# A change to a kernel

A Trainium2 kernel in raw Bass. Each change is traced through the code before it is run; then its result is given, and at the end why.

## The inputs

The reference program's inputs, by name, type and shape:

~~~text
x: float32 [8, 100, 256]
ctx_512: float32 [8, 1444, 64]
L0_xattn_Wq: float32 [256, 256]
L0_xattn_Wkv_expand: float32 [512, 64]
L0_xattn_Wout: float32 [256, 256]
L0_ffn_router_w: float32 [8, 256]
L0_ffn_gate_up_proj: float32 [8, 256, 1024]
L0_ffn_down_proj: float32 [8, 512, 256]
L0_ffn_shared_gate_w: float32 [256, 512]
L0_ffn_shared_up_w: float32 [256, 512]
L0_ffn_shared_down_w: float32 [512, 256]
L1_xattn_Wq: float32 [2048, 256]
L1_xattn_w_kc_q: float32 [16, 128, 192]
L1_xattn_w_kc_kv: float32 [16, 128, 64]
L1_xattn_W_qr: float32 [16, 192, 64]
L1_xattn_W_kr: float32 [16, 64, 64]
L1_xattn_Wo: float32 [256, 2048]
L1_ffn_w_gate: float32 [1024, 256]
L1_ffn_w_up: float32 [1024, 256]
L1_ffn_w_down: float32 [256, 1024]
L1_ffn_ln_weight: float32 [1024]
~~~

## The kernel

This version passes the check below. Parts that the changes do not touch are left out, as marked.

~~~python
from contextlib import ExitStack
import concourse.bass as bass
from concourse import mybir
F32 = mybir.dt.float32
F32R = mybir.dt.float32r
BF16 = mybir.dt.bfloat16
I32 = mybir.dt.int32
ALU = mybir.AluOpType
ACT = mybir.ActivationFunctionType
AX = mybir.AxisListType
B, S, D = 8, 100, 256
T = B * S
HT = T // 2
DC = D // 128
LC, CD = 1444, 64
NH, HD = 16, 16
# ... lines 17 to 22 left out
KT = 12
KP = -(-LC // KT)
KL = LC - (KP - 1) * KT
GH = NH // 2
GQ = GH * S
MT = -(-NH * S // 128)
MN = 482
MSTART = (0, 481, 962)
# ... lines 31 to 52 stand in the diff
MASKED = -1e30
TR = 128
NT = NE + (T - NE) // TR
NTE = -(-T // TR)
EBUF, XBUF = 3, 3
PT_BUF = 5
# ... lines 59 to 66 left out
def added(j):
    return (KT - 1) * (j // KT) + max(j % KT, 1)
def max_bank(b, i):
    return 4 if b or (i > EARLY and i % 2) else 0
def groups_for(i):
    return (min(128 * (i + 1), NH * S) - 1) // HT + 1
def build(nc, x, ctx_in, wq0, wkv0, wout0, router, gate_up, down, sh_gate, sh_up, sh_down,
          wq1, kcq, kckv, wqr, wkr, wo1, fg, fu, fd, lnw, rope_q, rope_kc, rope_ks, out):
    with ExitStack() as ctx:
        def sem(name):
            return ctx.enter_context(nc.semaphore(name))
# ... lines 78 to 86 left out
        def place(name, shape, dt=F32):
            at = cursor[0]
            cursor[0] += size_of(shape, dt)
            assert cursor[0] <= total, (name, cursor[0])
            return nc.alloc_sbuf_tensor_at(name, shape, dt, offset=slab_at + at)
# ... lines 92 to 145 left out
        kv = [place(f"kv{i}", [KP, KT, CD]) for i in range(2)]
        craw = [place(f"craw{i}", [KP, KT, CD]) for i in range(2)]
        ropekc = place("ropekc", [KP, KT, CD])
        ropeks = place("ropeks", [KP, KT, CD])
# ... lines 150 to 153 left out
        acc = [place(f"acc{i}", [KP, 2, HT]) for i in range(2)]
# ... lines 155 to 163 left out
        end = place("end", [S, NE])
        before_t = place("before_t", [S, NT, NE])
        owner_f = place("owner_f", [S, NT])
        slot_f = place("slot_f", [S, B])
# ... lines 168 to 177 stand in the diff
        xnT = place("xnT", [128, DC, T])
        wqT = place("wqT", [128, DC, NG, 128])
        wkT = place("wkT", [CD, NG, 128])
# ... lines 181 to 202 left out
        vT = place("vT", [128, HT])
# ... lines 204 to 222 left out
        xs_dram = nc.dram_tensor("xs_scratch", [NT * TR, D], F32, kind="Internal").ap()
        ys_dram = nc.dram_tensor("ys_scratch", [NT * TR, D], F32, kind="Internal").ap()
        cursor[0] = after_stage
        khl = [place(f"khl{i}", [128, LC], F32R) for i in range(2)]
        kh1 = [place(f"kh1{i}", [CD + 1, LC], F32R) for i in range(2)]
        qh = [place(f"qh{i}", [128, NH * S], F32R) for i in range(2)]
        ql = [place(f"ql{i}", [CD + 1, NH * S], F32R) for i in range(2)]
        xyz = [place(f"xyz{i}", [128, 3, HG, S]) for i in range(2)]
        pt = [place(f"pt{i}", [KP, 2, HT]) for i in range(PT_BUF)]
# ... lines 232 to 243 left out
        ps = ctx.enter_context(nc.psum_tensor("ps", [128, 8, 512], F32))
# ... lines 245 to 287 left out
            sem("qbig_done"), sem("rope_done"), sem("q_done"), sem("q_hi"), sem("q_lo"))
        m_done, m_reduced, max_ready, m_turned, m_kept = sem("m_done"), sem("m_reduced"), sem("max_ready"), sem("m_turned"), sem("m_kept")
        max_row = [sem(f"max_row{i}") for i in range(2)]
# ... lines 291 to 298 stand in the diff
            sem("g_done"), sem("u_done"), sem("silu1_done"), sem("h1_part"), sem("h1_square"))
        varh_ready, rstdh_ready, hq_ready, hq_turned, hq_kept = (
            sem("varh_ready"), sem("rstdh_ready"), sem("hq_ready"), sem("hq_turned"), sem("hq_kept"))
# ... lines 302 to 330 left out
        def load_keys(sp, b):
            if b >= 2:
                sp.wait_ge(kv_ready, KT // 2 * (b - 1))
            c = craw[b % 2]
            sp.dma_start(c[0:KP - 1, :, :], ctx_in[b, 0:(KP - 1) * KT, :].rearrange("(p t) d -> p t d", t=KT)).then_inc(ld_craw[b % 2], 16)
            sp.dma_start(c[KP - 1:KP, 0:KL, :], ctx_in[b, (KP - 1) * KT:LC, :].rearrange("(p t) d -> p t d", t=KL)).then_inc(ld_craw[b % 2], 16)
# ... lines 337 to 342 stand in the diff
            sp.dma_start(wq_n[:, :, :], wq0.rearrange("(r p) d -> p r d", p=128)).then_inc(ld_w0, 16)
            sp.dma_start(wkv_n[:, :, :], wkv0.rearrange("(r p) d -> p r d", p=128)).then_inc(ld_w0, 16)
            sp.dma_start(wout_n[:, :, :], wout0.rearrange("(r p) d -> p r d", p=128)).then_inc(ld_w0, 16)
# ... lines 346 to 353 left out
            sp.dma_start(xs_dram.rearrange("(t p) d -> p t d", p=TR),
                         zero[:, :].unsqueeze(1).to_broadcast([TR, NT, D])).then_inc(xs_cleared, 16)
# ... lines 356 to 362 left out
            for dst, src in ((ropekc, rope_kc), (ropeks, rope_ks)):
                sp.dma_start(dst[0:KP - 1, :, :], src[0:(KP - 1) * KT, :].rearrange("(p t) d -> p t d", t=KT)).then_inc(ld_rk, 16)
                sp.dma_start(dst[KP - 1:KP, 0:KL, :], src[(KP - 1) * KT:LC, :].rearrange("(p t) d -> p t d", t=KL)).then_inc(ld_rk, 16)
# ... lines 366 to 383 left out
            sp.dma_start(lnw_b[:, :], lnw.rearrange("(a n) -> a n", a=1).to_broadcast([S, F1])).then_inc(ld_lnw, 16)
            for b in range(B):
# ... lines 386 to 391 left out
                    sp.dma_start(row[:, 128 * i0:128 * i0 + n * w].rearrange("a (i q) -> a i q", q=w),
                                 nmr[b % 2][i0:i0 + n, 0:w].bitcast(F32)).then_inc(max_row[b % 2], 16)
                if b + 2 < B:
# ... lines 395 to 400 stand in the diff
                sp.wait_ge(y_stored[i], 16 * B // 2)
        def rotate_keys(pool, step, b, j):
            c, k = craw[b % 2], kv[b % KV_BUF]
            h = CD // 2
            r, t = slice(0, key_rows(2 * j)), slice(2 * j, 2 * j + 2)
            if j == 0:
                pool.wait_ge(ld_craw[b % 2], 32 * (b // 2 + 1))
                if b >= KV_BUF:
                    pool.wait_ge(pv_done, PSLOTS * (b - KV_BUF + 1))
            nc.gpsimd.tensor_tensor(kcos[r, :, :], c[r, t, :], ropekc[r, t, :], ALU.mult)
            nc.gpsimd.tensor_tensor(ksin[r, :, 0:h], c[r, t, h:CD], ropeks[r, t, 0:h], ALU.mult)
            step(nc.gpsimd.tensor_tensor(ksin[r, :, h:CD], c[r, t, 0:h], ropeks[r, t, h:CD], ALU.mult))
            nc.gpsimd.tensor_tensor(k[r, t, :], kcos[r, :, :], ksin[r, :, :], ALU.add).then_inc(kv_ready, 1)
            pool.wait_ge(kv_ready, KT // 2 * b + j + 1)
        def add_weights(pool, j):
            q, t = j // KT, j % KT
# ... lines 417 to 419 left out
            r, total = slice(0, key_rows(t)), acc[q % 2]
            if t == 1 and q >= 2:
                pool.wait_ge(sums_done, q - 1)
            if t > 1:
                pool.wait_ge(p_added, (KT - 1) * q + t - 1)
            before = pt[(j - 1) % PT_BUF] if t == 1 else total
            nc.gpsimd.tensor_tensor(total[r, :, :], before[r, :, :], pt[j % PT_BUF][r, :, :], ALU.add).then_inc(p_added, 1)
# ... lines 427 to 433 left out
        def _(pool):
            steps = [0]
            def step(ins):
                steps[0] += 1
                ins.then_inc(pool_step, 1)
                pool.wait_ge(pool_step, steps[0])
# ... lines 440 to 472 left out
            for i in range(B + 2):
                if i < B:
                    pool.wait_ge(s0_max, i + 1)
                    nc.gpsimd.tensor_tensor(sm[i % 2][:, :, :], sm[i % 2][:, :, :],
                                            mx0[i % 2][:, :].unsqueeze(2).to_broadcast([S, NH, S]),
# ... lines 478 to 489 left out
            for i in range(3):
                if i:
                    for j in range(KT // 2):
# ... lines 493 to 505 left out
            for i in range(2):
                step(nc.gpsimd.memset(nm3[:, :, :], 0.0))
                nc.gpsimd.memset(kh1[i][CD:CD + 1, :].bitcast(F32), 1.0).then_inc(tails_set, 1)
                pool.wait_ge(tails_set, i + 1)
            for b in range(B):
                for s in range(SLOTS):
                    if s % 2:
                        add_weights(pool, PSLOTS * b + s // 2)
                    if b and s == X4_SLOT:
                        norm_x4(pool, power, b - 1)
                    if b and s == H_NORM_SLOT:
                        norm_h(pool, power, b - 1)
                    if b + 2 < B and s in ROTATE_SLOT:
                        rotate_keys(pool, step, b + 2, ROTATE_SLOT.index(s))
# ... lines 520 to 522 left out
        def _(pe):
            mm, turn = nc.tensor.matmul, nc.tensor.transpose
# ... lines 525 to 566 left out
            for n in range(2):
                pe.wait_ge(w_kept, 8 + 2 * n)
                for g in range(NG):
                    o = proj_bank()
                    for c in range(DC):
                        last = mm(o[:, 0:HT], wqT[:, c, g, :], xnT[:, c, HT * n:HT * n + HT], start=c == 0, stop=c == DC - 1)
# ... lines 573 to 575 left out
                    mm(o[:, 0:HT], wkT[:, g, :], ctx0T[:, HT * n:HT * n + HT], start=True, stop=True).then_inc(proj_done, 1)
                    job += 1
            for b in range(B):
                o = proj_bank()
                mm(o[0:S, 0:D], ctx0T[:, S * b:S * b + S], wvT[:, :], start=True, stop=True).then_inc(proj_done, 1)
# ... lines 581 to 627 left out
            def qb_head(h):
                if h == 0:
                    pe.wait_ge(ld_st2, 32)
                for c in range(DC):
                    last = mm(ps[:, h % 4, QB * c:QB * c + QB], wq1_n[:, h, 128 * c:128 * c + 128], kcq_n[:, h, :],
# ... lines 633 to 638 left out
            for step in range(B + 3):
                if step < B:
# ... lines 641 to 646 left out
                    tok = slice(S * b, S * b + S)
                    for g in range(NG):
                        for i in range(HG):
                            p = slice(HS * i, HS * i + HS)
                            last = mm(ps[0:S, i, S * g:S * g + S], qT[p, g, tok], kT[p, g, tok], start=True, stop=True)
                    last.then_inc(s0_done, 1)
                if 1 <= step <= B:
                    b = step - 1
                    pe.wait_ge(s0_exp, b + 1)
                    for half in range(2):
                        if half == 1:
                            pe.wait_ge(p0_kept_a, b + 1)
                        elif b:
# ... lines 660 to 675 left out
                    for i in range(HG):
                        for g in range(NG):
                            h = HG * g + i
                            last = mm(ps[HS * i:HS * i + HS, 6, S * g:S * g + S], vaug[:, b, h, :],
# ... lines 680 to 695 left out
                if 2 <= step <= B + 1:
# ... lines 697 to 700 left out
                    for c in range(DC):
                        last = mm(ps[0:S, 7, 0:D], oT[:, c, :], woutT[:, c, :], start=c == 0, stop=c == DC - 1)
# ... lines 703 to 716 left out
            def rank_tokens():
# ... lines 718 to 720 left out
                mm(ps[0:S, 7, ROUTE_AT:ROUTE_AT + B * NE], tri[:, :], flat, start=True, stop=False)
                for d in range(1, B):
                    mm(ps[0:S, 7, ROUTE_AT + NE * d:ROUTE_AT + NE * B], ones[0:S, 0:1].to_broadcast([S, S]),
                       flat[:, 0:NE * (B - d)], start=False, stop=d == B - 1)
                for b in range(B):
                    last = mm(ps[0:S, 7, TOTAL_AT:TOTAL_AT + NE], ones[0:S, 0:1].to_broadcast([S, S]), eq[:, b, :],
# ... lines 727 to 729 left out
            for k in range(2 * FM):
# ... lines 731 to 733 left out
                for a, done in ((0, sg_done), (1, su_done)):
                    for c in range(DC):
                        last = mm(ps[:, 2 * (k % 2) + a, 0:HT], sgu[:, c, a, 128 * m:128 * m + 128],
                                  xnT[:, c, HT * n:HT * n + HT], start=c == 0, stop=c == DC - 1)
# ... lines 738 to 740 left out
            for b in range(B):
# ... lines 742 to 744 left out
                for m in range(FM):
                    last = mm(ps[0:S, 4 + b % 2, 0:D], hs[:, m, S * b:S * b + S], sdn[:, m, :],
# ... lines 747 to 757 left out
            def expert_in(t, a):
# ... lines 759 to 765 left out
                for m in range(FM):
                    for c in range(DC):
                        last = mm(ps[:, 2 * (t % 2) + a, TR * m:TR * m + TR],
# ... lines 769 to 771 left out
            def expert_out(t):
# ... lines 773 to 777 left out
                for m in range(FM):
                    last = mm(ps[:, 6 + t % 2, 0:D], hT[t % 2][:, m, :], edn[t % EBUF][:, m, :], start=m == 0, stop=m == FM - 1)
# ... lines 780 to 811 left out
            def q_big(b, g):
# ... lines 813 to 816 left out
                for i in range(HG):
                    h = HG * g + i
                    for c in range(DC):
                        mm(ps[:, 4, S * i:S * i + S], wqb[:, c, h, 0:128], x3T[:, c, :], start=c == 0, stop=c == DC - 1)
                for i in range(HG // 2):
                    h = HG * g + 2 * i
                    for c in range(DC):
                        last = mm(ps[:, 5, S * i:S * i + S], wqt[:, c, h:h + 2, :].rearrange("p h q -> p (h q)"),
                                  x3T[:, c, :], start=c == 0, stop=c == DC - 1)
                last.then_inc(qbig_done, 1)
            def q_latent(b, g):
                k = NG * b + g
                pe.wait_ge(rope_done, k + 1)
                if k:
                    pe.wait_ge(q_lo, k)
                if g == 2 and b >= 2:
                    pe.wait_ge(x3_ready, b - 1)
                for i in range(0, HG, 2):
                    for j in range(3):
                        for a in range(2):
                            last = mm(ps[CD * a:CD * a + CD, 6, S * (i // 2):S * (i // 2) + S], amat[:, HG * g + i + a, j, :],
                                      xyz[k % 2][:, j, i + a, :], start=j == 0, stop=j == 2)
                last.then_inc(q_done, 1)
            def turn_keys(b, j):
                pe.wait_ge(kv_ready, KT // 2 * b + 2 * j + 2)
# ... lines 842 to 848 stand in the diff
                                ident[0:key_rows(t), 0:key_rows(t)])
                last.then_inc(k_turned, 1)
            def max_tile(b, i):
                k = MT * b + i
                if i == 0:
                    pe.wait_ge(k_kept, 3 * (b + 1))
                if i == 0 or b == 0:
                    pe.wait_ge(q_lo, NG * b + (groups_for(i) if b == 0 and i < EARLY else NG))
# ... lines 857 to 869 stand in the diff
                turn(ps[0:MT, 6, 0:128], nmx[b % 2][:, :], ident[:, :]).then_inc(m_turned, 1)
            def scores(k):
                b, c, t = k // SLOTS, k % SLOTS // LANE + PAIRS * (k % 2), k // 2 % KT
# ... lines 873 to 876 left out
                keys = slice(key_start(t), key_start(t) + key_rows(t))
                for lhs, rhs, first in ((khl[b % 2], qh[b % 2], True), (kh1[b % 2], ql[b % 2], False)):
                    last = mm(ps[0:key_rows(t), k % 2, 0:HT], lhs[:, keys], rhs[:, HT * c:HT * c + HT],
                              start=first, stop=not first)
                last.then_inc(s_done, 1)
            def values(j):
# ... lines 883 to 889 stand in the diff
                              start=t == 0, stop=t == KT - 1)
                last.then_inc(pv_done, 1)
# ... lines 892 to 898 stand in the diff
                    last = mm(ps[CD * a:CD * a + CD, 7, 0:HT], ones[0:KP, :], acc[q % 2][:, a, :], start=True, stop=True)
                last.then_inc(sums_done, 1)
            def attention_out(b):
                pe.wait_ge(c_ready, PAIRS * (b + 1))
                if b + 2 < B:
                    pe.wait_ge(q_lo, NG * (b + 2) + 2)
                for h in range(GH):
                    last = mm(ps[0:S, 6, 0:D], ct[:, S * h:S * h + S], bmat[:, h, :], start=h == 0, stop=h == GH - 1)
                last.then_inc(o_done, 1)
            def maxima_read(b, s):
                if b + 2 < B:
                    pe.wait_ge(m_reduced, 3 * (MT * (b + 2) + sum(x < s for x in M_SLOT)))
            def turn_xq(b):
                pe.wait_ge(xq_ready, b + 1)
                maxima_read(b, XQ_SLOT)
# ... lines 914 to 917 left out
            def gate_and_up(b, half):
                maxima_read(b, GU_SLOT[half])
                if half:
                    pe.wait_ge(h1_part, 2 * b + 1)
                else:
                    pe.wait_ge(xq_kept, b + 1)
                    pe.wait_ge(x3_ready, b + 1)
                    for n in range(2):
                        for c in range(DC):
                            last = mm(ps[0:S, 5 + n, :], xqT[:, c, :], wgT[:, c, 512 * n:512 * n + 512],
                                      start=c == 0, stop=c == DC - 1)
                    last.then_inc(g_done, 1)
                for c in range(DC):
                    last = mm(ps[0:S, 4, :], xqT[:, c, :], wuT[:, c, 512 * half:512 * half + 512],
                              start=c == 0, stop=c == DC - 1)
                last.then_inc(u_done, 1)
            def turn_hq(b):
                pe.wait_ge(hq_ready, b + 1)
                maxima_read(b, HQ_SLOT)
# ... lines 937 to 940 left out
            def ffn_down(b):
                pe.wait_ge(hq_kept, b + 1)
                maxima_read(b, DOWN_SLOT)
                for f in range(FC):
                    last = mm(ps[0:S, 5, 0:D], hqT[:, f, :], wdT[:, f, :], start=f == 0, stop=f == FC - 1)
                last.then_inc(down1_done, 1)
            def feed_forward_read(b, s):
                if s > XQ_SLOT:
                    pe.wait_ge(xq_kept, b + 1)
                if s > GU_SLOT[1]:
                    pe.wait_ge(h1_part, 2 * b + 2)
                if s > HQ_SLOT:
                    pe.wait_ge(hq_kept, b + 1)
                if s > DOWN_SLOT:
# ... lines 955 to 961 left out
            q_latent(0, 0)
# ... lines 963 to 966 left out
            q_latent(0, 1)
# ... lines 968 to 970 left out
            q_latent(0, 2)
            max_tile(0, 3)
            q_latent(0, 3)
# ... lines 974 to 976 left out
            for b in range(B):
                pe.wait_ge(m_kept, b + 1)
                if b >= 2:
                    pe.wait_ge(y_ready, b - 1)
# ... lines 981 to 997 stand in the diff
                        if s == OUT_SLOT:
                            attention_out(b - 1)
                        if s == XQ_SLOT:
                            turn_xq(b - 1)
                        if s in GU_SLOT:
                            gate_and_up(b - 1, GU_SLOT.index(s))
                        if s == HQ_SLOT:
                            turn_hq(b - 1)
                        if s == DOWN_SLOT:
                            ffn_down(b - 1)
                    if b + 1 < B:
                        if s in M_SLOT:
                            if b:
                                feed_forward_read(b - 1, s)
# ... lines 1012 to 1018 stand in the diff
            gate_and_up(B - 1, 0)
            gate_and_up(B - 1, 1)
            pe.wait_ge(h1_part, 2 * B)
# ... lines 1022 to 1024 left out
        def _(act):
            def keep(dst, src, **more):
                return nc.scalar.activation(dst, src, ACT.Copy, **more)
            act.wait_ge(set_up, SET_UP)
            for n in range(10):
                act.wait_ge(w_turned, n + 1)
                o = ps[:, 4 + n % 4, :]
                if n == 0:
                    last = keep(wqT[:, :, :, :].rearrange("p c g (i s) -> p (c g i) s", s=HS)[:, :, 0:HD],
                                o.rearrange("p (j d) -> p j d", d=HD))
                elif n == 1:
                    keep(wkT[:, :, :].rearrange("p g (i s) -> p (g i) s", s=HS)[:, :, 0:HD],
                         o[0:CD, 0:D].rearrange("p (j d) -> p j d", d=HD))
                    last = keep(wvT[:, :], o[0:CD, D:2 * D])
                elif n == 2:
                    last = keep(woutT[:, :, :].rearrange("p c n -> p (c n)"), o)
                elif n in (3, 4):
                    last = keep(ctx0T[:, HT * (n - 3):HT * (n - 2)], o[0:CD, 0:HT])
                elif n == 5:
                    last = keep(routerT[:, :, :].rearrange("p c e -> p (c e)"), o[:, 0:DC * NE])
                else:
                    j = n - 6
                    last = keep(xnT[:, :, 2 * S * j:2 * S * (j + 1)], o[:, 0:2 * DC * S].rearrange("p (c q) -> p c q", c=DC))
                last.then_inc(w_kept, 1)
            for job in range(0, 24, 2):
                act.wait_ge(proj_done, job + 1)
                o = ps[:, job % 4, :]
                if job < 16:
                    last = keep(qT[:, job // 2 % NG, HT * (job // 8):HT * (job // 8 + 1)], o[:, 0:HT])
                else:
                    last = keep(vaug[:, job - 16, :, 0:HD], o[0:S, 0:D].rearrange("p (h d) -> p h d", d=HD))
                last.then_inc(proj_kept_a, 1)
            for j in range(2):
                act.wait_ge(st_turned, j + 1)
                keep(wkrT[:, 8 * j:8 * j + 8, :].rearrange("p h d -> p (h d)"), ps[0:RD, 4 + j, :]).then_inc(st_kept, 1)
            for i in range(ST1):
# ... lines 1061 to 1064 left out
                if i < 8:
                    t = o[0:RD, 0:2 * QB].rearrange("p (a q) -> p a q", a=2)
                    l, h = lxyz[i % 2], QB // 2
                    keep(l[:, :, 0, :], t[:, :, 0:128])
                    keep(l[:, :, 1, 0:h], t[:, :, h:QB])
                    keep(l[:, :, 1, h:128], t[:, :, 0:128 - h])
                    keep(l[:, :, 2, 0:RD], t[:, :, 128:QB])
                    last = keep(l[:, :, 2, RD:128], t[:, :, 128 - h:QB - h])
                else:
                    last = keep(woT[i % 2][:, :, :].rearrange("p a n -> p (a n)"), o)
                last.then_inc(st_kept, 1)
            for step in range(B + 3):
                if 1 <= step <= B:
# ... lines 1078 to 1081 left out
                    keep(pT[:, 0:8, :].rearrange("p (a j) q -> p a (j q)", a=2), ps[0:S, 4:6, 0:HT]).then_inc(p0_kept_a, 1)
# ... lines 1083 to 1086 left out
                if 1 <= step <= B:
# ... lines 1088 to 1090 left out
                    keep(wqb[:, :, h, :], o[:, :, 0:128])
                    keep(wqt[:, :, h, :], o[:, :, 128:QB]).then_inc(qb_kept_a, 1)
                if 1 <= step <= B:
# ... lines 1094 to 1096 left out
                    keep(vT[:, :], ps[:, 6, 0:HT]).then_inc(vT_kept, 1)
                if 2 <= step <= B + 1:
                    act.wait_ge(o0_turned, step - 1)
                    keep(oT[:, :, :].rearrange("p c q -> p (c q)"), ps[:, 4, 0:DC * S]).then_inc(o0_kept, 1)
                if step >= 3:
# ... lines 1102 to 1104 left out
                    keep(xnT[:, :, S * b:S * b + S], o).then_inc(xn2_kept, 1)
            act.wait_ge(top_ready, 1)
            nc.scalar.activation(gatev[:, :], top[:, :], ACT.Sigmoid).then_inc(gate_ready, 1)
            for k in range(2 * FM):
# ... lines 1109 to 1111 left out
                nc.scalar.activation(sg[k % 2][:, 0:HT], ps[:, 2 * (k % 2), 0:HT], ACT.Silu).then_inc(sh_silu, 1)
            def keep_slots(t):
# ... lines 1114 to 1116 left out
                keep(xsT[t % 2][:, :, :].rearrange("p c q -> p (c q)"), ps[:, 4 + t % 2, 0:DC * TR]).then_inc(xsT_kept, 1)
            def keep_out(t):
# ... lines 1119 to 1121 left out
                keep(ysb[t % 2][:, :], ps[:, 6 + t % 2, 0:D]).then_inc(ys_kept, 1)
# ... lines 1123 to 1135 left out
            for n in range(6):
# ... lines 1137 to 1139 left out
                if i < 2:
                    last = keep((wgT, wuT)[i][:, half, :], o)
                else:
                    last = keep(wdT[:, 4 * half:4 * half + 4, :].rearrange("p f n -> p (f n)"), o)
                last.then_inc(fq_kept, 1)
            def keep_x3(b):
                act.wait_ge(x3_turned, b + 1)
                keep(x3T[:, :, :].rearrange("p c q -> p (c q)"), ps[:, 4, 0:DC * S]).then_inc(x3_kept, 1)
            def keep_q(b, g):
                k = NG * b + g
                act.wait_ge(q_done, k + 1)
                if g == 0 and b >= 2:
                    act.wait_ge(s_done, SLOTS * (b - 1))
                for p in (0, CD):
                    own = qh[b % 2][p:p + CD, HT * g:HT * g + HT].rearrange("p (i a q) -> p i a q", a=2, q=S)
                    for a in range(2):
                        last = nc.scalar.activation(own[:, :, a, :],
                                                    ps[CD * a:CD * a + CD, 6, 0:2 * S].rearrange("p (i q) -> p i q", q=S), ACT.Copy)
                last.then_inc(q_hi, 1)
            def keep_keys(b, j):
# ... lines 1160 to 1164 left out
                keep(kh1[b % 2][0:CD, k0:k0 + n], ps[0:CD, 7, 0:n])
                keep(khl[b % 2][CD:128, k0:k0 + n], ps[0:CD, 7, 0:n]).then_inc(k_hi, 1)
            def keep_max(b):
                act.wait_ge(m_turned, b + 1)
# ... lines 1169 to 1179 stand in the diff
                keep(xqT[:, :, :].rearrange("p c q -> p (c q)"), o[:, 0:DC * S]).then_inc(xq_kept, 1)
            def silu_gate(b):
                act.wait_ge(g_done, b + 1)
                if b:
# ... lines 1184 to 1189 left out
            def turn_hq(b):
                act.wait_ge(hq_turned, b + 1)
                o = ps[:, 4, :].bitcast(BF16)
                keep(hqT[:, :, :].rearrange("p f q -> p (f q)"), o[:, 0:FC * S]).then_inc(hq_kept, 1)
# ... lines 1194 to 1196 left out
            keep_q(0, 0)
            keep_keys(0, 2)
            for g in range(1, NG):
                keep_q(0, g)
            keep_max(0)
            for b in range(B):
                for s in range(SLOTS):
# ... lines 1204 to 1206 left out
                    if j >= PT_BUF and k % 2 == 0:
                        act.wait_ge(pv_done, j - PT_BUF + 1)
                        act.wait_ge(p_added, added(j - PT_BUF))
                    rows = key_rows(j % KT)
                    nc.scalar.activation(pt[j % PT_BUF][0:rows, k % 2, :], ps[0:rows, k % 2, 0:HT], ACT.Exp).then_inc(p_ready, 1)
                    if b + 1 < B:
                        if s == X_SLOT:
# ... lines 1214 to 1223 stand in the diff
                        if s == GU_SLOT[0]:
                            silu_gate(b - 1)
                        if s == SQ_SLOT:
                            square_h(b - 1)
                        if s == HQ_SLOT:
# ... lines 1229 to 1235 stand in the diff
            turn_hq(B - 1)
        @block.vector
        def _(dve):
            steps = [0]
            tt, ts, stt = nc.vector.tensor_tensor, nc.vector.tensor_scalar, nc.vector.scalar_tensor_tensor
            def step(ins):
                steps[0] += 1
                ins.then_inc(dve_step, 1)
                dve.wait_ge(dve_step, steps[0])
# ... lines 1245 to 1254 left out
            for b in range(B):
                ts(xn[:, b, :], x_sb[:, b, :], mv[:, b, 0:1], rstd[:, b:b + 1], ALU.subtract, ALU.mult).then_inc(xn_ready, 1)
            for job in range(1, 24, 2):
                dve.wait_ge(proj_done, job + 1)
                o = ps[:, job % 4, :]
                if job < 16:
                    last = nc.vector.tensor_copy(kT[:, job // 2 % NG, HT * (job // 8):HT * (job // 8 + 1)], o[:, 0:HT])
# ... lines 1262 to 1272 left out
            for s in range(B + 3):
                if s < B:
# ... lines 1275 to 1278 left out
                    tt(m[:, :, :].rearrange("p (i g) k -> p i g k", i=HG),
                       ps[0:S, 0:HG, 0:HT].rearrange("p i (g k) -> p i g k", g=NG),
                       mask[:, :].unsqueeze(1).unsqueeze(1).to_broadcast([S, HG, NG, S]), ALU.add).then_inc(s0_masked, 1)
                    dve.wait_ge(s0_masked, s + 1)
                    nc.vector.tensor_reduce(mx0[s % 2][:, :], m[:, :, :], AX.X, ALU.max).then_inc(s0_max, 1)
                if 1 <= s <= B:
# ... lines 1285 to 1288 left out
                    nc.vector.tensor_copy(pT[:, 8:16, :].rearrange("p (a j) q -> p a (j q)", a=2), ps[0:S, 4:6, 0:HT])\
# ... lines 1290 to 1295 left out
                if 2 <= s <= B + 1:
                    b = s - 2
                    dve.wait_ge(out0_done, b + 1)
                    tt(x_sb[:, b, :], x_sb[:, b, :], ps[0:S, 7, 0:D], ALU.add).then_inc(x1_ready, 1)
# ... lines 1300 to 1304 left out
                    ts(xn[:, b, :], x_sb[:, b, :], mv[:, b, 0:1], rstd[:, b:b + 1], ALU.subtract, ALU.mult).then_inc(xn2_ready, 1)
                if 1 <= s <= B:
# ... lines 1307 to 1311 left out
                    step(nc.vector.reciprocal(rec0[:, :], o[:, :, HD]))
                    tt(ao[:, :].rearrange("p (h d) -> p h d", d=HD), o[:, :, 0:HD],
                       rec0[:, :].unsqueeze(2).to_broadcast([S, NH, HD]), ALU.mult).then_inc(ao_ready, 1)
            dve.wait_ge(logits_done, 1)
            lg = ps[0:S, 6, LG_AT:LG_AT + B * NE].rearrange("p (b e) -> p b e", e=NE)
            def over(v):
                return v.unsqueeze(2).to_broadcast([S, B, NE])
            nc.vector.tensor_reduce(top[:, :], lg, AX.X, ALU.max).then_inc(top_ready, 1)
            dve.wait_ge(top_ready, 1)
            step(tt(eq[:, :, :], lg, over(top[:, :]), ALU.is_equal))
            step(tt(cand[:, :, :], eq[:, :, :], order[:, :].unsqueeze(1).to_broadcast([S, B, NE]), ALU.mult))
            step(nc.vector.tensor_reduce(pick[:, :], cand[:, :, :], AX.X, ALU.max))
            tt(eq[:, :, :], cand[:, :, :], over(pick[:, :]), ALU.is_equal).then_inc(oh_ready, 1)
            dve.wait_ge(gate_ready, 1)
            for b in range(B):
                ts(xn[:, b, :], xn[:, b, :], gatev[:, b:b + 1], None, ALU.mult)
# ... lines 1328 to 1330 left out
            step(tt(over_n[:, :, :], total.unsqueeze(2).to_broadcast([S, NE, NTE]),
                    step_j[:, :].unsqueeze(1).to_broadcast([S, NE, NTE]), ALU.is_gt))
            step(nc.vector.tensor_reduce(need[:, :], over_n[:, :, :], AX.X, ALU.add))
            step(tt(begin_part[:, :, :], need[:, :].unsqueeze(1).to_broadcast([S, NE, NE]), ahead[:, :, :], ALU.mult))
            step(nc.vector.tensor_reduce(begin[:, :], begin_part[:, :, :], AX.X, ALU.add))
            step(tt(cand[:, :, :], rank, begin[:, :].unsqueeze(1).to_broadcast([S, B, NE]), ALU.add))
            step(tt(cand[:, :, :], cand[:, :, :], eq[:, :, :], ALU.mult))
            step(nc.vector.tensor_reduce(slot_f[:, :], cand[:, :, :], AX.X, ALU.add))
            nc.vector.tensor_copy(slot[:, :], slot_f[:, :]).then_inc(slot_ready, 1)
            step(stt(end[:, :], need[:, :], float(TR), begin[:, :], ALU.mult, ALU.add))
            step(tt(before_t[:, :, :], end[:, :].unsqueeze(1).to_broadcast([S, NT, NE]),
                    step_t[:, :].unsqueeze(2).to_broadcast([S, NT, NE]), ALU.is_le))
# ... lines 1343 to 1348 left out
            def quantise_weight(i):
                dve.wait_ge(w_mean, i + 1)
                step(ts(wmean[:, i:i + 1], wsum[:, i:i + 1], 1.0 / (F1 * D), Q_EPS, ALU.mult, ALU.max))
                step(nc.vector.reciprocal(winv[:, i:i + 1], wmean[:, i:i + 1]))
                step(ts(fw[:, :], fw[:, :], winv[:, i:i + 1], 1.0, ALU.mult, ALU.min))
                step(ts(fw[:, :], fw[:, :], -1.0, ROUND, ALU.max, ALU.add))
                ts(fq[i][:, :], fw[:, :], ROUND, None, ALU.subtract).then_inc(w_scaled, 1)
            for k in range(2 * FM):
# ... lines 1357 to 1359 left out
                tt(hs[:, m, HT * n:HT * n + HT], sg[k % 2][:, 0:HT], ps[:, 2 * (k % 2) + 1, 0:HT], ALU.mult).then_inc(hs_ready, 1)
# ... lines 1361 to 1365 left out
            for b in range(B):
                dve.wait_ge(sd_done, b + 1)
                tt(x_sb[:, b, :], x_sb[:, b, :], ps[0:S, 4 + b % 2, 0:D], ALU.add).then_inc(x_shared, 1)
            for t in range(NT):
# ... lines 1370 to 1373 left out
                tt(hT[t % 2][:, :, :].rearrange("p m q -> p (m q)"), sg[t % 2][:, :], ps[:, 2 * (t % 2) + 1, :], ALU.mult)\
# ... lines 1375 to 1381 left out
            for b in range(B):
                tt(x_sb[:, b, :], x_sb[:, b, :], xn[:, b, :], ALU.add).then_inc(x2_ready, 1)
# ... lines 1384 to 1391 left out
            def norm_x3(b):
                if b:
                    dve.wait_ge(x3_turned, b)
                ts(xn3[:, :], x_sb[:, b, :], mv[:, b, 0:1], rstd[:, b:b + 1], ALU.subtract, ALU.mult).then_inc(xn3_ready, 1)
            def rope(b, g):
# ... lines 1397 to 1401 left out
                for j in range(2):
                    tt(o[:, j, :, :], ps[:, 4, 0:HT].rearrange("p (i q) -> p i q", i=HG),
                       ropeq[:, j, :].unsqueeze(1).to_broadcast([128, HG, S]), ALU.mult)
                for j in range(2):
                    for a in range(2):
                        last = tt(o[CD * j:CD * j + CD, 2, a:HG:2, :],
                                  ps[CD * a:CD * a + CD, 5, 0:HT // 2].rearrange("p (i q) -> p i q", i=HG // 2),
                                  ropeq[CD * a:CD * a + CD, 2 + j, :].unsqueeze(1).to_broadcast([CD, HG // 2, S]), ALU.mult)
                last.then_inc(rope_done, 1)
            def low_q(b, g):
                k = NG * b + g
                cols = slice(HT * g, HT * g + HT)
                dve.wait_ge(q_hi, k + 1)
                for a in range(2):
                    low = ql[b % 2][0:CD, cols].rearrange("p (i a q) -> p i a q", a=2, q=S)[:, :, a, :]
                    high = qh[b % 2][CD * a:CD * a + CD, cols].rearrange("p (i a q) -> p i a q", a=2, q=S)[:, :, a, :]
                    last = tt(low, ps[CD * a:CD * a + CD, 6, 0:2 * S].rearrange("p (i q) -> p i q", q=S), high.bitcast(F32), ALU.subtract)
                last.then_inc(q_lo, 1)
            def reduce_max(b, i):
# ... lines 1421 to 1423 left out
                for n in range(3):
                    dve.wait_ge(m_done, 3 * (MT * b + i) + n + 1)
                    nc.vector.tensor_reduce(nm3[0:w, i, n:n + 1], ps[0:w, max_bank(b, i) + n, 0:MN], AX.X, ALU.max)\
                      .then_inc(m_reduced, 1)
            def join_max(b):
                dve.wait_ge(m_reduced, 3 * MT * (b + 1))
# ... lines 1430 to 1432 left out
            def low_keys(b, j):
                dve.wait_ge(k_hi, 3 * b + j + 1)
                k0 = key_start(4 * j)
# ... lines 1436 to 1449 stand in the diff
                dve.wait_ge(x3_ready, b + 1)
                step(nc.vector.bn_stats(stats4[:, :], x_sb[:, b, :]))
                step(nc.vector.bn_aggr(mv4[:, :], stats4[:, :]))
                ts(veps4[:, :], mv4[:, 1:2], LN_EPS, None, ALU.add).then_inc(var4_ready, 1)
            def quantise_x(b):
# ... lines 1455 to 1458 left out
                step(ts(xn4[:, :], x_sb[:, b, :], mv4[:, 0:1], rstd4[:, 0:1], ALU.subtract, ALU.mult))
                step(nc.vector.tensor_reduce(qsc[:, 4:5], xn4[:, :], AX.X, ALU.max, apply_absolute_value=True))
                step(ts(qsc[:, 4:5], qsc[:, 4:5], Q_EPS, None, ALU.max))
                step(nc.vector.reciprocal(qsc[:, 5:6], qsc[:, 4:5]))
                step(ts(qsc[:, 5:6], qsc[:, 5:6], Q_MAX, None, ALU.mult))
                step(ts(xn4[:, :], xn4[:, :], qsc[:, 5:6], ROUND, ALU.mult, ALU.add))
                ts(qsc[:, 2:3], qsc[:, 4:5], 1.0 / Q_MAX, wmean[0:S, 0:1], ALU.mult, ALU.mult)
                ts(qsc[:, 3:4], qsc[:, 4:5], 1.0 / Q_MAX, wmean[0:S, 1:2], ALU.mult, ALU.mult)
                ts(xq[:, :], xn4[:, :], ROUND, Q_MAX, ALU.subtract, ALU.min).then_inc(xq_ready, 1)
            def hidden(b, half):
                dve.wait_ge(silu1_done, b + 1)
                dve.wait_ge(u_done, 2 * b + half + 1)
                cols = slice(512 * half, 512 * half + 512)
                stt(h1[:, cols], ps[0:S, 4, :], qsc[:, 3:4], sg1[:, cols], ALU.mult, ALU.mult).then_inc(h1_part, 1)
            def hidden_norm(b):
                dve.wait_ge(h1_square, b + 1)
                ts(vh[:, :], ssq[:, 0:1], 1.0 / F1, RMS_EPS, ALU.mult, ALU.add).then_inc(varh_ready, 1)
            def quantise_h(b, part):
                if part == 0:
                    dve.wait_ge(rstdh_ready, b + 1)
                    step(stt(h1[:, :], h1[:, :], rstdh[:, 0:1], lnw_b[:, :], ALU.mult, ALU.mult))
                elif part == 1:
                    step(nc.vector.tensor_reduce(qsc[:, 6:7], h1[:, :], AX.X, ALU.max, apply_absolute_value=True))
                    step(ts(qsc[:, 6:7], qsc[:, 6:7], Q_EPS, None, ALU.max))
                    step(nc.vector.reciprocal(qsc[:, 7:8], qsc[:, 6:7]))
                    step(ts(qsc[:, 7:8], qsc[:, 7:8], Q_MAX, None, ALU.mult))
                    step(ts(qsc[:, 0:1], qsc[:, 6:7], 1.0 / Q_MAX, wmean[0:S, 2:3], ALU.mult, ALU.mult))
                elif part == 2:
                    step(ts(h1[:, :], h1[:, :], qsc[:, 7:8], ROUND, ALU.mult, ALU.add))
# ... lines 1488 to 1491 left out
            def result(b):
# ... lines 1493 to 1495 left out
                stt(y[b % 2][:, :], ps[0:S, 5, 0:D], qsc[:, 0:1], x_sb[:, b, :], ALU.mult, ALU.add).then_inc(y_ready, 1)
# ... lines 1497 to 1503 left out
            low_q(0, 0)
# ... lines 1505 to 1508 left out
            low_q(0, 1)
# ... lines 1510 to 1512 left out
            low_q(0, 2)
            reduce_max(0, 3)
            low_q(0, 3)
            for i in range(EARLY, MT):
                reduce_max(0, i)
            join_max(0)
# ... lines 1519 to 1537 stand in the diff
                        if s == SQ_SLOT:
                            hidden_norm(b - 1)
                        if s in QH_SLOT:
                            quantise_h(b - 1, QH_SLOT.index(s))
                        if s == DOWN_SLOT:
                            result(b - 1)
                    if b + 1 < B and s in M_SLOT:
                        reduce_max(b + 1, M_SLOT.index(s))
                        if s == M_SLOT[-1]:
# ... lines 1547 to 1552 stand in the diff
            hidden(B - 1, 0)
            hidden(B - 1, 1)
            hidden_norm(B - 1)
            for part in range(4):
                quantise_h(B - 1, part)
            result(B - 1)
def rope_tables():
    import numpy as np
    def table(length, dim):
        inv = (np.float32(1.0) / np.power(np.float32(10000.0), np.arange(0, dim, 2, dtype=np.float32) / np.float32(dim))).astype(np.float32)
        f = np.arange(length, dtype=np.float32)[:, None] * inv[None, :]
# ... lines 1564 to 1579 left out
def kernel(**inputs):
# ... lines 1581 to 1587 left out
    for name in _INS + list(tables):
        a = _np.ascontiguousarray(tables[name] if name in tables else inputs[name])
        arrays[f"in_{name}_dram"] = a
        args.append(nc.dram_tensor(f"in_{name}_dram", a.shape, _mybir.dt.from_np(a.dtype), kind="ExternalInput").ap())
    args.append(nc.dram_tensor("out_0_dram", (B, S, D), F32, kind="ExternalOutput").ap())
# ... lines 1593 to 1595 left out
~~~

## The check

Each version is built for the chip and then run in the instruction-level simulator with its race detector on. The run must end, and the outputs must be finite and agree with the reference within bounds. A version can fail by a data race, a semaphore race, a deadlock, NaN or inf, wrong values, a read of memory that it has not written, or a refusal by the build. The simulator fills memory that was never written with NaN and refuses most reads of bytes that still belong to an earlier tile.

## Change 1, to the kernel above

~~~diff
--- before.py
+++ after.py
@@ -31,22 +31,24 @@
 F1 = 1024
 FC = F1 // 128
 SLOTS = NG * KT
-LAG = 3
+PHASE = 4
 PSLOTS = SLOTS // 2
 LANE = 2 * KT
 PAIRS = NG // 2
-KEEP_AT, SUM_AT, DIVIDE_AT = 3, 5, 7
+SUM_AT, COPY_AT, INVERT_AT, DIVIDE_AT = 3, 4, 7, 11
+RP, RN = 16, HT // 16
 X_SLOT = 0
-KEY_SLOT = (9, 10, 12)
-BIG_SLOT = (1, 4, 7, 10)
-LAT_SLOT = (4, 7, 10, 12)
-M_SLOT = (14, 18, 22, 24, 26, 28, 30, 32, 34, 36, 37, 39, 40)
-MX_SLOT = 42
-OUT_SLOT = 9
-XQ_SLOT, GU_SLOT = 17, (19, 21)
-SQ_SLOT, QH_SLOT = 22, (25, 28, 31, 34)
-HQ_SLOT, DOWN_SLOT = 38, 41
-X4_SLOT, H_NORM_SLOT = 11, 24
+KEY_SLOT = (8, 10, 14)
+BIG_SLOT = (1, 5, 9, 13)
+LAT_SLOT = (7, 11, 15, 19)
+LQ_SLOT = (8, 12, 16, 20)
+M_SLOT = (21, 23, 25, 26, 28, 30, 32, 33, 35, 36, 38, 39, 41)
+MX_SLOT = 44
+OUT_SLOT, QX_SLOT = 12, 15
+XQ_SLOT, GU_SLOT = 20, (22, 24)
+SQ_SLOT, QH_SLOT = 25, (28, 31, 34, 37)
+HQ_SLOT, DOWN_SLOT = 40, 43
+X4_SLOT, H_NORM_SLOT = 13, 26
 ROTATE_SLOT = (4, 5, 7, 8, 10, 11)
 LN_EPS, RMS_EPS, Q_EPS, Q_MAX = 1e-5, 1e-6, 1e-5, 127.0
 ROUND = 12582912.0
@@ -168,10 +170,12 @@
         assert cursor[0] <= after_qb
         cursor[0] = after_qb
         kv += [place(f"kv{i}", [KP, KT, CD]) for i in range(2, KV_BUF)]
-        ctu = place("ctu", [128, GQ])
         ct = place("ct", [128, GQ])
         lnw_b = place("lnw_b", [S, F1])
-        inv = place("inv", [128, HT])
+        sums = [place(f"sums{i}", [CD + 1, HT]) for i in range(2)]
+        spread = [place(f"spread{i}", [128, HT]) for i in range(2)]
+        inv = [place(f"inv{i}", [2 * RP, RN]) for i in range(2)]
+        inv_dram = nc.dram_tensor("inv_scratch", [2, 2 * HT], F32, kind="Internal").ap()
         end_3 = cursor[0]
         after_stage = max(end_1, end_2, end_3)
         cursor[0] = after_stage
@@ -291,8 +295,10 @@
         k_hi = sem("k_hi")
         s_done, p_ready, p_added, pv_done = (
             sem("s_done"), sem("p_ready"), sem("p_added"), sem("pv_done"))
-        c_kept, sums_done, c_ready, o_done, x3_ready = (
-            sem("c_kept"), sem("sums_done"), sem("c_ready"), sem("o_done"), sem("x3_ready"))
+        sums_done, sums_kept, sums_inverted, inv_written, c_ready, o_done, x3_ready = (
+            sem("sums_done"), sem("sums_kept"), sem("sums_inverted"), sem("inv_written"), sem("c_ready"), sem("o_done"), sem("x3_ready"))
+        sums_spread = [sem(f"sums_spread{i}") for i in range(2)]
+        inv_spread = [sem(f"inv_spread{i}") for i in range(2)]
         var4_ready, rstd4_ready, xq_ready, xq_turned, xq_kept = (
             sem("var4_ready"), sem("rstd4_ready"), sem("xq_ready"), sem("xq_turned"), sem("xq_kept"))
         g_done, u_done, silu1_done, h1_part, h1_square = (
@@ -337,6 +343,21 @@
         def store_y(sp, b):
             sp.wait_ge(y_ready, b + 1)
             sp.dma_start(out[b], y[b % 2][:, :]).then_inc(y_stored[b % 2], 16)
+        def spread_sums(sp, q):
+            sp.wait_ge(sums_kept, q + 1)
+            if q >= 2:
+                sp.wait_ge(sums_inverted, q - 1)
+            for a in range(2):
+                sp.dma_start(inv[q % 2][RP * a:RP * a + RP, :],
+                             sums[q % 2][CD * a:CD * a + 1, :].rearrange("a (p n) -> a p n", p=RP)).then_inc(sums_spread[q % 2], 16)
+            sp.wait_ge(sums_inverted, q + 1)
+            sp.dma_start(inv_dram[q % 2:q % 2 + 1, :].rearrange("a (p n) -> (a p) n", p=2 * RP), inv[q % 2][:, :]).then_inc(inv_written, 16)
+            sp.wait_ge(inv_written, 16 * (q + 1))
+            if q >= 2:
+                sp.wait_ge(c_ready, q - 1)
+            for a in range(2):
+                sp.dma_start(spread[q % 2][CD * a:CD * a + CD, :],
+                             inv_dram[q % 2:q % 2 + 1, HT * a:HT * a + HT].to_broadcast([CD, HT])).then_inc(inv_spread[q % 2], 16)
         @block.sync
         def _(sp):
             sp.dma_start(x_sb[:, :, :], x.rearrange("b s d -> s b d")).then_inc(ld_x, 16)
@@ -395,6 +416,10 @@
                     load_keys(sp, b + 2)
                 if b >= 2:
                     store_y(sp, b - 2)
+                if b:
+                    spread_sums(sp, PAIRS * b - 1)
+                spread_sums(sp, PAIRS * b)
+            spread_sums(sp, PAIRS * B - 1)
             store_y(sp, B - 2)
             store_y(sp, B - 1)
             for i in range(2):
@@ -842,7 +867,7 @@
                 if 3 * b + j:
                     pe.wait_ge(k_kept, 3 * b + j)
                 if j == 0 and b >= 2:
-                    pe.wait_ge(c_ready, PAIRS * (b - 1))
+                    pe.wait_ge(sums_kept, PAIRS * (b - 1))
                 for t in range(4 * j, 4 * j + 4):
                     at = key_start(t) - key_start(4 * j)
                     last = turn(ps[0:CD, 7, at:at + key_rows(t)], kv[b % KV_BUF][0:key_rows(t), t, :],
@@ -857,13 +882,10 @@
                 w = m_rows(i)
                 before = k - 2 if b == 0 and i > EARLY else k - 1
                 for n in range(3):
-                    if before >= 0 and n:
+                    if before >= 0:
                         pe.wait_ge(m_reduced, 3 * before + n + 1)
-                    elif before >= 0:
-                        pe.wait_ge(m_reduced, 3 * before + 2)
-                    r, keys = slice(CD * (n % 2), CD * (n % 2) + CD), khl[b % 2] if n % 2 else kh1[b % 2]
-                    mm(ps[0:w, max_bank(b, i) + n, 0:MN], qh[b % 2][r, 128 * i:128 * i + w],
-                              keys[r, MSTART[n]:MSTART[n] + MN], start=True, stop=True).then_inc(m_done, 1)
+                    mm(ps[0:w, max_bank(b, i) + n, 0:MN], qh[b % 2][:, 128 * i:128 * i + w],
+                              khl[b % 2][:, MSTART[n]:MSTART[n] + MN], start=True, stop=True).then_inc(m_done, 1)
             def turn_max(b):
                 pe.wait_ge(tails_set, 2)
                 pe.wait_ge(max_ready, b + 1)
@@ -883,7 +905,7 @@
                 b, t, q = j // PSLOTS, j % KT, j // KT
                 pe.wait_ge(p_ready, 2 * j + 2)
                 if t == 0 and q >= 2:
-                    pe.wait_ge(c_kept, q - 1)
+                    pe.wait_ge(c_ready, q - 1)
                 r = slice(0, key_rows(t))
                 for a in range(2):
                     last = mm(ps[CD * a:CD * a + CD, 2 + q % 2, 0:HT], kv[b % KV_BUF][r, t, :], pt[j % PT_BUF][r, a, :],
@@ -892,7 +914,7 @@
             def sum_weights(q):
                 pe.wait_ge(p_added, (KT - 1) * (q + 1))
                 if q:
-                    pe.wait_ge(c_ready, q)
+                    pe.wait_ge(sums_kept, q)
                 if q % PAIRS == 0 and q // PAIRS + 1 < B:
                     pe.wait_ge(k_kept, 3 * (q // PAIRS + 2))
                 for a in range(2):
@@ -981,17 +1003,11 @@
                 for s in range(SLOTS):
                     k = SLOTS * b + s
                     scores(k)
-                    if k >= LAG and k % 2 == LAG % 2:
-                        values((k - LAG) // 2)
-                    if (b or s >= LANE) and s % LANE == SUM_AT:
-                        sum_weights(PAIRS * b + s // LANE - 1)
                     if b + 1 < B:
                         if s == X_SLOT:
                             turn_x3(b + 1)
                         if s in BIG_SLOT:
                             q_big(b + 1, BIG_SLOT.index(s))
-                        if s in LAT_SLOT:
-                            q_latent(b + 1, LAT_SLOT.index(s))
                     if b + 1 < B and s in KEY_SLOT:
                         turn_keys(b + 1, KEY_SLOT.index(s))
                     if b:
@@ -1012,7 +1028,15 @@
                             max_tile(b + 1, M_SLOT.index(s))
                         if s == MX_SLOT:
                             turn_max(b + 1)
-            values(PSLOTS * B - 1)
+                    if s % PHASE == PHASE - 1 and k >= PHASE:
+                        for j in range(k // PHASE * (PHASE // 2) - PHASE // 2, k // PHASE * (PHASE // 2)):
+                            values(j)
+                    if (b or s >= LANE) and s % LANE == SUM_AT:
+                        sum_weights(PAIRS * b + s // LANE - 1)
+                    if b + 1 < B and s in LAT_SLOT:
+                        q_latent(b + 1, LAT_SLOT.index(s))
+            for j in range(PSLOTS * B - PHASE // 2, PSLOTS * B):
+                values(j)
             sum_weights(PAIRS * B - 1)
             attention_out(B - 1)
             turn_xq(B - 1)
@@ -1169,11 +1193,11 @@
                 if b >= 2:
                     act.wait_ge(max_row[b % 2], 32 * (b // 2))
                 nc.scalar.activation(nmr[b % 2][:, :], ps[0:MT, 6, 0:128], ACT.Copy).then_inc(m_kept, 1)
-            def keep_context(q):
-                act.wait_ge(pv_done, KT * (q + 1))
-                if q >= PAIRS:
-                    act.wait_ge(c_ready, q - PAIRS + 1)
-                keep(ctu[:, HT * (q % 2):HT * (q % 2) + HT], ps[:, 2 + q % 2, 0:HT]).then_inc(c_kept, 1)
+            def keep_sums(q):
+                act.wait_ge(sums_done, q + 1)
+                if q >= 2:
+                    act.wait_ge(sums_spread[q % 2], 32 * (q // 2))
+                keep(sums[q % 2][:, :], ps[0:CD + 1, 7, 0:HT]).then_inc(sums_kept, 1)
             def keep_xq(b):
                 act.wait_ge(xq_turned, b + 1)
                 o = ps[:, 4, :].bitcast(BF16)
@@ -1214,10 +1238,10 @@
                             keep_x3(b + 1)
                         if s in KEY_SLOT:
                             keep_keys(b + 1, KEY_SLOT.index(s))
-                        if s in LAT_SLOT:
-                            keep_q(b + 1, LAT_SLOT.index(s))
-                    if (b or s >= LANE) and s % LANE == KEEP_AT:
-                        keep_context(PAIRS * b + s // LANE - 1)
+                        if s in LQ_SLOT:
+                            keep_q(b + 1, LQ_SLOT.index(s))
+                    if (b or s >= LANE) and s % LANE == COPY_AT:
+                        keep_sums(PAIRS * b + s // LANE - 1)
                     if b:
                         if s == XQ_SLOT:
                             keep_xq(b - 1)
@@ -1229,7 +1253,7 @@
                             turn_hq(b - 1)
                     if b + 1 < B and s == MX_SLOT:
                         keep_max(b + 1)
-            keep_context(PAIRS * B - 1)
+            keep_sums(PAIRS * B - 1)
             keep_xq(B - 1)
             silu_gate(B - 1)
             square_h(B - 1)
@@ -1436,14 +1460,16 @@
                 n = key_start(4 * j + 4) - k0
                 tt(khl[b % 2][0:CD, k0:k0 + n], ps[0:CD, 7, 0:n], kh1[b % 2][0:CD, k0:k0 + n].bitcast(F32), ALU.subtract)\
                     .then_inc(k_kept, 1)
+            def invert_sums(q):
+                dve.wait_ge(sums_spread[q % 2], 32 * (q // 2 + 1))
+                nc.vector.reciprocal(inv[q % 2][:, :], inv[q % 2][:, :]).then_inc(sums_inverted, 1)
             def divide(q):
-                dve.wait_ge(sums_done, q + 1)
-                dve.wait_ge(c_kept, q + 1)
+                dve.wait_ge(inv_spread[q % 2], 32 * (q // 2 + 1))
+                dve.wait_ge(pv_done, KT * (q + 1))
                 if q >= PAIRS and q % PAIRS == 0:
                     dve.wait_ge(o_done, q // PAIRS)
                 cols = slice(HT * (q % 2), HT * (q % 2) + HT)
-                step(nc.vector.reciprocal(inv[:, :], ps[:, 7, 0:HT]))
-                tt(ct[:, cols], ctu[:, cols], inv[:, :], ALU.mult).then_inc(c_ready, 1)
+                tt(ct[:, cols], ps[:, 2 + q % 2, 0:HT], spread[q % 2][:, :], ALU.mult).then_inc(c_ready, 1)
             def residual(b):
                 dve.wait_ge(o_done, b + 1)
                 tt(x_sb[:, b, :], x_sb[:, b, :], ps[0:S, 6, 0:D], ALU.add).then_inc(x3_ready, 1)
@@ -1519,19 +1545,21 @@
             norm_x3(1)
             for b in range(B):
                 for s in range(SLOTS):
+                    if (b or s >= LANE) and s % LANE == INVERT_AT:
+                        invert_sums(PAIRS * b + s // LANE - 1)
                     if (b or s >= LANE) and s % LANE == DIVIDE_AT:
                         divide(PAIRS * b + s // LANE - 1)
                     if b + 1 < B:
                         if s in BIG_SLOT:
                             rope(b + 1, BIG_SLOT.index(s))
-                        if s in LAT_SLOT:
-                            low_q(b + 1, LAT_SLOT.index(s))
+                        if s in LQ_SLOT:
+                            low_q(b + 1, LQ_SLOT.index(s))
                         if s in KEY_SLOT:
                             low_keys(b + 1, KEY_SLOT.index(s))
                     if b:
                         if s == OUT_SLOT:
                             residual(b - 1)
-                        if s == LAT_SLOT[-1]:
+                        if s == QX_SLOT:
                             quantise_x(b - 1)
                         if s in GU_SLOT:
                             hidden(b - 1, GU_SLOT.index(s))
@@ -1547,6 +1575,7 @@
                             join_max(b + 1)
                     if s == MX_SLOT and b + 2 < B:
                         norm_x3(b + 2)
+            invert_sums(PAIRS * B - 1)
             divide(PAIRS * B - 1)
             residual(B - 1)
             quantise_x(B - 1)
~~~

### Trace

**1. Hunks in order.**
- Constants: LAG gives way to PHASE=4; the slot tables move; RP=16, RN=25.
- SBUF: `ctu` and the old `inv` go; `sums`, `spread` and a small `inv` come in pairs, plus DRAM `inv_dram`.
- Semaphores: `c_kept` goes; `sums_kept`, `sums_inverted`, `inv_written`, `sums_spread[2]`, `inv_spread[2]` come.
- SP: `spread_sums`, called at 2b-1 and 2b.
- PE: `turn_keys` and `sum_weights` (bank 7) wait on `sums_kept`; `max_tile` uses 128-row operands and other waits; `values` (banks 2, 3) waits on `c_ready`; issue order changes.
- ACT: `keep_sums` replaces `keep_context`; `keep_q` moves to LQ_SLOT.
- DVE: `invert_sums`; `divide` reads PSUM and `spread`; `low_q` and `quantise_x` move.

**2. Do the phased values cover every j?** At k=7, `k // PHASE * 2 - 2` gives j=0,1; k=11 gives 2,3; k=27 gives 10,11; k=383 gives 188,189; the tail gives 190,191. That is all 192. ACT at k=2j waits for `values(j-5)`. Odd j has it issued after scores(2j-3), even j after scores(2j-5). Both precede scores(2j), so PT_BUF=5 does not lock.

**3. Banks 2 and 3.** `values(12w)` runs at k=24w+7 and waits `c_ready, q - 1`, meaning divide(w-2), which DVE issues at slot 11 of window w-1. For w=2 it is divide(0). DVE first waits `pv_done, KT * (q + 1)`, so write and read are ordered both ways.

**4. Bank 7.** `sum_weights` runs at slots 3 and 27, `turn_keys` at 8, 10, 14. For b=2, `turn_keys(3,0)` waits `sums_kept` 4, so sum 3, copied at slot 4, has been read. `sum_weights(4)` at slot 27 waits `k_kept` 12, covering batch 3's keys. `keep_sums` reads rows 0 to 64, all written by the two 64-row matmuls.

**5. The DMA round trip.** For q=2 both inbound DMAs bring `sums_spread[0]` to 64, which is what `invert_sums(2)` awaits. The store into `inv_dram` waits `sums_inverted` 3, and the reads wait `inv_written` 48, the full count; the Trainium skill's DMA page demands such a completion wait. Could the store of q=2 overwrite row 0 while q=0's broadcast still reads it? `invert_sums(2)` follows `divide(0)` on DVE, and `divide(0)` waited `inv_spread[0]` 32, so the broadcast had landed. `sums[q % 2]` reuse is closed by the `sums_spread` wait in `keep_sums`; `spread` reuse by `c_ready, q - 1`.

**6. SP order.** In batch b it takes the row loads, key loads, `store_y(b-2)`, then q=2b-1 (slot 3) and q=2b (slot 27). `y_ready` b-1 comes from slot 43 of the batch before. At b=2 nothing waited for lies behind a later SP entry.

**7. Operands.** `divide` has one PSUM input and one SBUF input, both from partition 0. The SBUF additions are 3200+3200+200 bytes against 4800 removed, a small growth. In `max_tile`, `khl` holds low keys in rows 0:64 and high keys in 64:128, and `qh` holds the high query twice, so the product is q_hi times (k_lo+k_hi), a sound maximum. `k_kept` follows both writers.

**8. Bank 6 early in a batch.** Latents run at 7, 11, 15, 19 and attention_out at 12. It waits `q_lo` for two latents; these are g=0 and g=1, read at 8 and 12. `q_latent` with g=2 waits `x3_ready`, so the residual's read is finished. ACT and DVE reach slot 12 with scores(12) already issued, so no cycle appears.

**9. Banks 4, 5, 6 in the second half.** The tables now interleave: XQ_SLOT=20, M_SLOT[0]=21, GU_SLOT[0]=22, M_SLOT[1]=23, GU_SLOT[1]=24. In the old tables M slots were 14, 18, 22 and GU was (19, 21), so no maximum tile fell between the two gate slots. Is the new one guarded?

Take b=1. At slot 22 PE issues `gate_and_up(0, 0)`, writing banks 5 and 6 (`ps[0:S, 5 + n, :]`) and bank 4 (`ps[0:S, 4, :]`). Its `maxima_read` waits `m_reduced` 3*(26+1)=81. The readers are `silu_gate(0)` on ACT, after `g_done`, and `hidden(0, 0)` on DVE, which reads `ps[0:S, 4, :]` after `silu1_done` and `u_done`.

At slot 23 PE runs `feed_forward_read(0, 23)`. `s > XQ_SLOT` holds and waits `xq_kept` 1, already met. `if s > GU_SLOT[1]` is 23 > 24, false, so the `h1_part` wait is skipped. The later tests against 40 and 43 are false too.

**10. Does `max_tile(2, 1)` wait for those readers by another road?** Since i=1 and b=2, the `k_kept` and `q_lo` waits are skipped. `before` = 27-1 = 26, so n=0 waits `m_reduced` 79, n=1 80, n=2 81. All were reached before slot 22's gate matmuls. They describe reduce_max(2, 0), which precedes `hidden` on DVE. The two matmuls' own completion increments to ACT and DVE send nothing back.

Could scores(23) carry an order? Its waits are in omitted lines. An exponential wait for reuse of bank 1 would concern k=21, while ACT takes `silu_gate` after the exponential of k=22. No `h1_part` or silu count is awaited in the printed code between. PE therefore runs straight from the gate matmuls into 482-column writes of banks 4, 5 and 6.

**11. Consequence.** `max_tile(2, 1)` n=0 overwrites bank 4 with no order against `hidden(0, 0)`; n=1 and n=2 do the same in banks 5 and 6 against `silu_gate`. The partitions overlap (0:100 against 0:128). The skill's PSUM page says a TensorE write meeting a ScalarE or VectorE read in one bank and quadrant raises a collision; here the data would also be replaced. `gate_and_up(0, 1)` at slot 24 waits `h1_part` 1, but that is after the overwrite.

**12. Remaining places.** Slot 21 is guarded by `xq_kept`; slot 25 by `h1_part` 2b+2; slot 41 by `hq_kept`. The change of the n=0 wait from +2 to +1 still covers its own bank. `quantise_x` at 15 follows Pool's norm at 13 and the residual at 12.

**13. Weighing.** The DMA chain, banks 2, 3, 7 and the phased order close. The missing guard at slot 23 recurs for b=1 to 6 and holds on any schedule, since no semaphore joins the parties. Wrong values would follow, but the race detector should meet the unordered PSUM accesses first. The forecast is a data race on banks 4 to 6.

Verdict before the run: it fails with a data race (chance of passing: 4 in 100).

### Result

The version failed with a data race.

~~~text
PsumBankConflict: PSUM bank conflict (core 0): Activation READ(ps) and the earlier PE WRITE(ps) both use PSUM bank 5, partitions 0-31, and nothing orders them: the earlier instruction is PE instruction #1805 and engine Activation is only synchronized with PE instructions through #1799.
Prior Instruction I-4290 :  PE Matmult wait:S[m_reduced]>=80 out=[dt.float32@ps_set+2560:[[4096, 128], [1, 482]]] in=[dt.float32r@khl0_181_set+481:[[1444, 128], [1, 482]], dt.float32r@qh0_185_set+128:[[1600, 128], [1, 128]]] start_tensor_calc=True stop_tensor_calc=True tile_size=(128, 128) tile_position=(0, 0)  update:S[m_done]++1
Current Instruction I-8152 : ACT Activation wait:S[g_done]>=1 out=[dt.float32@sg1_206_set:[[1024, 100], [1, 1024]]] in=[dt.float32@ps_set+2560:[[4096, 100], [1, 1024]], 0, dt.float32@qsc_82_set+2:[[8, 100], [1, 1]], 0] func=ActivationFunctionType.Silu  update:S[silu1_done]++1
~~~

## Trying a fix

Steps 9 to 11 found it: I-4290 (`m_reduced` 80, 482 columns) is n=1 of `max_tile(2, 1)` at slot 23, writing bank 5; I-8152 (`g_done` 1) is `silu_gate(0)` still reading it. `feed_forward_read` needs the `h1_part` count of `hidden(b, 0)` past `GU_SLOT[0]`.

~~~diff
--- before.py
+++ after.py
@@ -970,4 +970,6 @@
                 if s > XQ_SLOT:
                     pe.wait_ge(xq_kept, b + 1)
+                if s > GU_SLOT[0]:
+                    pe.wait_ge(h1_part, 2 * b + 1)
                 if s > GU_SLOT[1]:
                     pe.wait_ge(h1_part, 2 * b + 2)
~~~

`hidden(b, 0)` follows `silu1_done` and reads bank 4 itself, so its `h1_part` orders both readers before slot 23's tile. That DVE and ACT work belongs to slot 22, whose scores are already issued, so no cycle appears; slot 24 waits for the same count anyway. No space is added. The remaining risk is a fault in later windows, where the DMA buffers and bank 3 are first reused. Chance of passing: 87 in 100.

The patched version passed the check.

The pass confirms the missing guard and, in the simulator, ended the forecast's worry about later windows; the patched version was not run on a chip. The patch cures the fault: the new wait stands before the n=0 tile, which needs `hidden` finished with bank 4. It gives up the overlap of PE's slot 23 tile and values with that work.

## Why change 1 failed

The deciding rule is on the Trainium skill's PSUM page: accesses by two engines to one bank and quadrant must be ordered, and an overlap there gives error 1004 and can give wrong data. Here the matmul could also replace the gate values before Silu reads them, so a chip could give wrong values (not run). Before the change the tiles sat at 14, 18 and 22 around gates 19 and 21; 22 > 21 made PE wait.

The trace in hindsight. Step 9 decided it, with step 10 supplying the wait of 80. The labels in step 10 are false: "scores(23)", "would concern k=21" and "the exponential of k=22" give slots; at b=1, `k = SLOTS * b + s` gives `scores(71)`, k=69 and k=70. The label "scores(12)" in step 8 is false in the same way: `attention_out` is first issued in the slots of b=1, where slot 12 issues `scores(60)`. The finding depends on none of these labels.

The remark in step 10 about score waits rested on left-out lines; the message settles it, since it says that nothing orders the matmul and the Silu read. The Pool ordering in step 12 also rests on left-out waits. The clash in bank 4 with `hidden(0, 0)` is not named by the message but follows likewise, and the patched version's wait orders it too. That version's pass also supports steps 2 to 8 as far as the simulator checks.

To carry over. When slot tables that share PSUM banks are retuned, merge them into one order and evaluate each slot-compared guard at every new position, especially a user that falls between two halves guarded only by `s > GU_SLOT[1]`.
